# A change to a kernel

A Trainium2 kernel in raw Bass. Each change is traced through the code before it is run; then its result is given, and at the end why.

## The inputs

From the reference program:

~~~python
kernel_name = 'mk_xattn_ffn_d4_seqx_r8_9af2fc'
~~~

The reference program's inputs, by name, type and shape:

~~~text
x: float32 [16, 256, 128]
ctx_512: float32 [16, 1601, 64]
L0_xattn_Wk: float32 [128, 128]
L0_xattn_bk: float32 [128]
L0_xattn_Wq: float32 [128, 128]
L0_xattn_bq: float32 [128]
L0_xattn_Wv: float32 [128, 128]
L0_xattn_bv: float32 [128]
L0_xattn_Wck: float32 [64, 128]
L0_xattn_bck: float32 [128]
L0_xattn_Wcq: float32 [128, 128]
L0_xattn_bcq: float32 [128]
L0_xattn_Wcv: float32 [64, 128]
L0_xattn_bcv: float32 [128]
L0_xattn_Wp: float32 [128, 128]
L0_xattn_bp: float32 [128]
L0_ffn_hasher_w: float32 [32, 128]
L0_ffn_keys: float32 [32, 32]
L0_ffn_values_down: float32 [32, 128, 32]
L0_ffn_values_up: float32 [32, 32, 128]
L0_ffn_scale: float32 [1]
L1_xattn_Wq: float32 [128, 128]
L1_xattn_Wkv: float32 [256, 64]
L1_xattn_Wo: float32 [128, 128]
L1_ffn_w1: float32 [512, 128]
L1_ffn_conv_w: float32 [512, 1, 3]
L1_ffn_conv_b: float32 [512]
L1_ffn_w2: float32 [128, 512]
L2_xattn_ln1_g: float32 [128]
L2_xattn_ln1_b: float32 [128]
L2_xattn_ln2_g: float32 [128]
L2_xattn_ln2_b: float32 [128]
L2_xattn_a1_wq: float32 [16, 128, 32]
L2_xattn_a1_wk: float32 [16, 128, 32]
L2_xattn_a1_wv: float32 [16, 128, 32]
L2_xattn_a1_li1_w: float32 [512, 128]
L2_xattn_a1_li1_b: float32 [128]
L2_xattn_a1_lnx_g: float32 [128]
L2_xattn_a1_lnx_b: float32 [128]
L2_xattn_a1_lny_g: float32 [128]
L2_xattn_a1_lny_b: float32 [128]
L2_xattn_a1_ln3_g: float32 [128]
L2_xattn_a1_ln3_b: float32 [128]
L2_xattn_a1_li2_w: float32 [128, 512]
L2_xattn_a1_li2_b: float32 [512]
L2_xattn_a1_li3_w: float32 [512, 128]
L2_xattn_a1_li3_b: float32 [128]
L2_xattn_a2_wq: float32 [16, 128, 32]
L2_xattn_a2_wk: float32 [16, 64, 32]
L2_xattn_a2_wv: float32 [16, 64, 32]
L2_xattn_a2_li1_w: float32 [512, 128]
L2_xattn_a2_li1_b: float32 [128]
L2_xattn_a2_lnx_g: float32 [128]
L2_xattn_a2_lnx_b: float32 [128]
L2_xattn_a2_lny_g: float32 [64]
L2_xattn_a2_lny_b: float32 [64]
L2_xattn_a2_ln3_g: float32 [128]
L2_xattn_a2_ln3_b: float32 [128]
L2_xattn_a2_li2_w: float32 [128, 512]
L2_xattn_a2_li2_b: float32 [512]
L2_xattn_a2_li3_w: float32 [512, 128]
L2_xattn_a2_li3_b: float32 [128]
L2_ffn_Wg: float32 [8, 128]
L2_ffn_ln_scale: float32 [8, 128]
L2_ffn_ln_bias: float32 [8, 128]
L2_ffn_W1: float32 [8, 128, 32]
L2_ffn_b1: float32 [8, 32]
L2_ffn_W2: float32 [8, 32, 128]
L2_ffn_b2: float32 [8, 128]
L3_xattn_Wq: float32 [128, 128]
L3_xattn_bq: float32 [128]
L3_xattn_Wk: float32 [64, 128]
L3_xattn_bk: float32 [128]
L3_xattn_Wv: float32 [64, 128]
L3_xattn_bv: float32 [128]
L3_xattn_Wo: float32 [128, 128]
L3_xattn_bo: float32 [128]
L3_ffn_Wg: float32 [16, 128]
L3_ffn_We_gate: float32 [16, 64, 128]
L3_ffn_We_up: float32 [16, 64, 128]
L3_ffn_We_down: float32 [16, 128, 64]
L3_ffn_Ws_gate: float32 [256, 128]
L3_ffn_Ws_up: float32 [256, 128]
L3_ffn_Ws_down: float32 [128, 256]
L3_ffn_Wsg: float32 [1, 128]
~~~

## The kernel

This version passes the check below. Parts that the changes do not touch are left out, as marked.

~~~python
from contextlib import ExitStack
import concourse.bass as bass
from concourse import mybir
F32 = mybir.dt.float32
BF16 = mybir.dt.bfloat16
U32 = mybir.dt.uint32
ALU = mybir.AluOpType
ACT = mybir.ActivationFunctionType
AX = mybir.AxisListType
P = 128
BATCH, TOK, C, CC, NKEY = 16, 256, 128, 64, 1601
HEADS = 16
QUADS = HEADS // 4
# ... lines 14 to 18 left out
K_PART = (0, 0, 0, 1, 1, 2)
Q_PART = (0, 1, 2, 0, 1, 0)
SLOTS = len(K_PART)
MAXROW = P - 1
V8 = 9
P_BUFS = 5
LAG = 2
LAG8 = 3
# ... lines 27 to 61 left out
        self.nc, self.ctx, self.stage = nc, ctx, stage
    def __call__(self, name, shape, dt=F32):
        return self.ctx.enter_context(self.nc.sbuf_tensor(f"{self.stage}_{name}", shape, dt))
def load_weights(nc, ctx, stage, pairs, prepare=None):
# ... lines 66 to 79 left out
def ln_stats(dve, S, L, tiles, rows=None):
    for t, x in enumerate(tiles):
        ins = dve.bn_stats(L.st[0:x.shape[0], t, :], x)
    L.chain(ins)
    for t, x in enumerate(tiles):
        ins = dve.bn_aggr(L.mv[0:x.shape[0], t, :], L.st[0:x.shape[0], t, :])
# ... lines 86 to 109 left out
        self.chain, self.count = chain, 0
class Source:
    def __init__(self, nk, mask, idx0, unit0, quad0):
        self.nk, self.mask = nk, mask
        self.tiles, self.chunks = key_tiles(nk), key_chunks(nk)
        self.T = len(self.tiles)
# ... lines 116 to 120 left out
    def schedule(self):
        last_unit, turn = (self.T - 4, self.T - 2) if self.T > 4 else (0, self.T - 1)
        steps = [(g, t) for g in range(QUADS) for t in range(self.T)]
        plan = [("unit", 0, k) for k in range(self.NU)] + [("turn", 0, 0)]
# ... lines 125 to 139 left out
    for nk, mask in specs:
# ... lines 141 to 144 left out
def core_pe(pe, S, A, s):
    def unit(g, k):
        u = s.unit0 + g * s.NU + k
        qt, h, c = s.unit(k)
        c0, n = s.chunks[c]
# ... lines 150 to 155 left out
    def turn(g):
        pe.wait_ge(S["max_rows"], s.quad0 + g + 1)
        for qt in range(QT):
            ins = pe.transpose(A.bank[2][0:4, qt * P:(qt + 1) * P], A.negmax[:, qt, :], A.ident[:, :])
        ins.then_inc(S["max_turned"], 1)
    def scores(g, t):
# ... lines 162 to 166 left out
        for h in range(4):
            k0, n = s.tiles[t]
            ins = A.scores(pe, A.S4[0:n, i % 2, h % 2, h // 2 * TOK:(h // 2 + 1) * TOK], s, g, h, k0, n)
        ins.then_inc(S["scores"], 1)
    def pv(g, t):
# ... lines 172 to 175 left out
        A.pv(pe, s, g, t, i % P_BUFS).then_inc(S["pv"], 1)
    for what, g, j in s.schedule():
        {"unit": unit, "turn": lambda g, _: turn(g), "scores": scores, "pv": pv}[what](g, j)
def core_act(act, S, A, s):
    for what, g, t in s.schedule():
        i = s.idx0 + g * s.T + t
        if what == "scores":
            act.wait_ge(S["scores"], i + 1)
            if i >= P_BUFS:
                act.wait_ge(S["pv"], i - P_BUFS + 1)
# ... lines 186 to 188 left out
        if what == "pv" and t == s.T - 1:
            act.wait_ge(S["pv"], i + 1)
            A.take_out(act, s.quad0 + g).then_inc(S["heads_out"], 1)
def core_pool(pool, S, A, s):
    for g in range(QUADS):
        for t in range(s.T):
            i = s.idx0 + g * s.T + t
            k0, n = s.tiles[t]
# ... lines 197 to 201 left out
            if s.mask == "causal":
                pool.affine_select(out=pr, in_=pr, pattern=[[0, 4], [1, TOK]], compare_op=ALU.is_ge, fill=0.0,
                                   base=-k0, channel_multiplier=-1).then_inc(S["masked"], 1)
                pool.wait_ge(S["masked"], i + 1)
            if s.mask == "after":
                pool.affine_select(out=A.kept[0:n, b, :], in_=pr, pattern=[[0, 4], [-1, TOK]], compare_op=ALU.is_gt,
                                   fill=0.0, base=k0, channel_multiplier=1).then_inc(S["masked"], 1)
# ... lines 209 to 211 left out
def core_dve(dve, S, A, s, chain):
    for what, g, k in s.schedule():
        if what == "unit":
            u = s.unit0 + g * s.NU + k
            qt, h, c = s.unit(k)
            n = s.chunks[c][1]
            dve.wait_ge(S["max_scores"], u + 1)
            if s.mask == "causal":
                if u:
                    dve.wait_ge(S["max_taken"], u)
                dve.tensor_tensor_reduce(A.junk[:, 0:n], A.bank[2 + u % 2][:, 0:n], A.past[:, qt, :], 1.0, -3.0e38,
                                         ALU.add, ALU.max, A.unit_max[:, qt, h, c:c + 1]).then_inc(S["max_taken"], 1)
# ... lines 224 to 234 left out
def tail_pe(pe, S, A, n):
    for k in range(n):
        if k == 0:
            pe.wait_ge(S["heads_out"], A.quads)
# ... lines 239 to 243 left out
    for qt in range(QT):
# ... lines 245 to 247 left out
    ins.then_inc(S["proj"], 1)
def tail_dve(dve, S, A, n):
    for k in range(n):
        dve.wait_ge(S["sums_wide"], k + 1)
        inv = A.inv[:, k % 2, :]
        dve.reciprocal(inv, A.S4[0:A.rows, k % 4 // 2, k % 2, :]).then_inc(S["sums_inv"], 1)
# ... lines 254 to 256 left out
    dve.wait_ge(S["proj"], 1)
class Core:
    def __init__(self, G, sb, scale, bufs=P_BUFS, split=True):
        self.S4, self.bank, self.ident = G.S4, G.bank, G.ident
        self.scale = scale
        self.probs = sb("probs", [P, bufs, 4 * TOK])
        self.rest = sb("rest", [P, bufs, 4 * TOK], BF16) if split else None
        self.unit_max = sb("unit_max", [P, QT, 4, 4])
        self.negmax = sb("negmax", [P, QT, 4])
        self.negmax_row = sb("negmax_row", [4, 2, TOK], BF16)
    def high(self, t, b, n):
        return t[0:n, b, :].bitcast(BF16)[:, 1::2]
    @staticmethod
    def place(h):
        return slice(h % 2 * 512 + h // 2 * TOK, h % 2 * 512 + (h // 2 + 1) * TOK)
PIECES = 4
class Ev:
    def __init__(self, kind, s=None, g=0, t=0, i=0, k=0, nxt=False, job=None, src=0, j=0, c=0, part=0, quad=0, r=0):
# ... lines 275 to 281 stand in the diff
    steps = [(s, g, t) for s in sources for g in range(QUADS) for t in range(s.T)]
    end = len(steps)
    at, units_at = {}, {}
    def put(n, kind, **k):
        at.setdefault(n, []).append(Ev(kind, **k))
# ... lines 287 to 289 left out
    free = cross.T * (QUADS - 1) - SPACE8
# ... lines 291 to 295 left out
    for s, g, nxt, start, stop in windows:
        n_units = cross.UNITS if s is cross else s.NU
        for k in range(n_units):
            n = start + k * (stop - start) // n_units
            ahead = n < 0
            if (with_next if ahead or nxt else with_core):
                units_at.setdefault(n + end * ahead, []).append(
                    Ev("unit", s=s, g=g, k=k, nxt=nxt or ahead, r=int(k == n_units - 1)))
        if with_next if nxt else with_core:
# ... lines 305 to 314 stand in the diff
        put(5, "x_turned")
# ... lines 316 to 332 stand in the diff
        done = sum(s.T for s in sources for g in range(QUADS) if sources.index(s) * QUADS + g <= quad)
# ... lines 334 to 360 stand in the diff
            e.of_row = by_row[a]
            by_row[a] += 1
            u += 1
        if e.kind in SIDE8:
            e.n = n
# ... lines 366 to 372 stand in the diff
            turns[e.s, e.g, e.nxt] = q
# ... lines 374 to 379 stand in the diff
        super().__init__(nk, mask, 0, 0, 0)
        self.full = nk // 512
        self.chunks = [(512 * c, min(512, nk - 512 * c)) for c in range((nk + 511) // 512)]
# ... lines 383 to 391 left out
def attention8(nc, G, stage, x_in, x_out, w, with_self):
    sources = [Source8(NKEY, None)] + [Source8(TOK, "causal")] * with_self
    ns = len(sources)
# ... lines 395 to 410 stand in the diff
        x_res, res = sb("x_res", [P, QT, C]), sb("res", [P, QT, C])
        xn = sb("xn", [P, QT, C])
# ... lines 413 to 420 stand in the diff
        inv = sb("inv1", [P, 4, QT, 1])
        attn = sb("attn", [P, QT, C])
        more = sb("more", [P, 4, QT, 8])
# ... lines 424 to 431 left out
        turned = {n: sb(f"{n}_by_dim", list(w[n].shape)) for n in names_w if n[0:2] in ("wq", "wk")}
        wq, wk = ([turned[f"{n}_{x}"] for x in "cs"[0:ns]] for n in ("wq", "wk"))
        wv, bq, bk, bv = ([W_sb[f"{n}_{x}"] for x in "cs"[0:ns]] for n in ("wv", "bq", "bk", "bv"))
        score_bank = [G.S4[:, 0, 0, :], G.S4[:, 0, 1, :], G.S4[:, 1, 0, :]]
        max_bank = [G.S4[:, 1, 1, :], G.bank[2][:, :], G.bank[3][:, :]]
        out_bank, side_bank = G.bank[0], G.bank[1]
        S = Sems(nc, ctx, stage, ["x_in", "ctx_in", "ahead_in", "x_res_in", "ln_done", "side_ps", "side_done", "part0", "left",
                                  "part1", "part2", "parts_out", "stacked", "max_in0", "max_in1", "max_scores0", "max_scores1",
# ... lines 440 to 449 stand in the diff
            L.prepare(pool, chain)
        load_weights(nc, ctx, stage, [(W_sb[n][...], w[n]) for n in names_w + names_b], prepare)
        s_bias = ctx.enter_context(nc.semaphore(f"{stage}_bias"))
# ... lines 453 to 475 left out
        def rows(a, depth):
            return slice(64 * a, 64 * a + depth)
        def keys_of(s, qt, c):
            c0, n = s.chunks[c]
# ... lines 480 to 484 left out
        def piece(j):
            return slice(*cross.chunks[j][0:1], sum(cross.chunks[j])) if j < n_pieces - 1 else slice(NKEY, W)
        def idx(e):
            return sources.index(e.s)
        def quad_of(e):
            return idx(e) * QUADS + e.g
# ... lines 491 to 494 left out
        def seg_sync(sp, plan, n_turns, p, prev, cur, nxt, ahead):
            if prev is None and cur is None:
                sp.dma_start(ctxT[1 - p][:, :], G.ctxT[nxt]).then_inc(S["ctx_in"], 16)
                sp.dma_start(x_sb[1 - p][:, :, :], x_in[nxt].rearrange("(t p) c -> p t c", p=P)).then_inc(S["x_in"], 16)
            if prev is not None:
                sp.dma_start(x_res[:, :, :], x_in[prev].rearrange("(t p) c -> p t c", p=P)).then_inc(S["x_res_in"], 16)
            for e in plan:
                if e.kind == "write_k":
# ... lines 503 to 532 stand in the diff
                    sp.dma_start(x_out[prev].rearrange("(t p) c -> p t c", p=P), res[:, :, :]).then_inc(S["x_out"], 16)
            for k in range(min(n_turns, 2)):
                sp.wait_ge(S[f"max_in{k}"], rows_in(n_turns - 1 - (n_turns - 1 - k) % 2))
            if ahead is not None:
# ... lines 537 to 539 left out
            S.next_iteration(sp)
        def seg_pe(pe, plan, n_turns, p, prev, cur, nxt, ahead):
            for e in plan:
# ... lines 543 to 549 stand in the diff
                    bank, c0 = max_bank[e.u % 3], q_col[idx(e)]
                    if is_tail(e):
                        for t in range(QT):
# ... lines 553 to 566 stand in the diff
                    k0 += k_col[idx(e)]
                    if e.i >= 1:
                        pe.wait_ge(S["probs"], 2 * e.i - 1)
                    if e.turn is not None:
                        pe.wait_ge(S[f"max_in{e.turn % 2}"], rows_in(e.turn))
                    q0, c0 = first_query(e.s, e.t), q_col[idx(e)]
# ... lines 573 to 594 stand in the diff
                if e.kind in SIDE8:
                    if e.n >= 1:
                        pe.wait_ge(S["side_done"], e.n)
# ... lines 598 to 601 left out
                    if e.kind == "k_cross":
                        if prev is None and cur is None:
                            pe.wait_ge(S["ctx_in"], 16)
                        c0, n = cross.chunks[e.c]
                        ins = pe.matmul(side_bank[:, 0:n], wk[0][:, :], ctxT[1 - p][:, c0:c0 + n], start=True, stop=True)
                    if e.kind == "v_cross":
                        for t in range(4 * e.j, min(4 * e.j + 4, cross.T)):
                            k0, n = cross.tiles[t]
                            ins = pe.matmul(side_bank[0:n, t % 4 * P:(t % 4 + 1) * P], ctxT[1 - p][:, k0:k0 + n], wv[0][:, :],
                                            start=True, stop=True)
                    if e.kind == "x_turned":
                        pe.wait_ge(S["ln_done"], 1)
                        for t in range(QT):
# ... lines 615 to 621 stand in the diff
                        for t in range(QT):
# ... lines 623 to 630 stand in the diff
                        for t in range(QT):
                            ins = pe.transpose(side_bank[:, t * P:(t + 1) * P], attn[:, t, :], A.ident[:, :])
                    if e.kind == "proj":
                        for t in range(QT):
                            ins = pe.matmul(side_bank[:, t * C:(t + 1) * C], attnT[:, t * P:(t + 1) * P], W_sb["w_plain"][:, :],
                                            start=True, stop=True)
                    ins.then_inc(S["side_ps"], 1)
# ... lines 638 to 647 stand in the diff
                        act.activation(by_pair(A.probs[0:n, b, a * 512:(a + 1) * 512])[:, :, q0:TOK],
# ... lines 649 to 655 stand in the diff
                    if e.kind == "turn":
                        if e.q >= 2:
                            act.wait_ge(S[f"max_in{e.q % 2}"], rows_in(e.q - 2))
                        ins = act.activation(A.negmax_row[0:4, e.q % 2, :], side_bank[0:4, 0:TOK], ACT.Copy)
# ... lines 660 to 666 stand in the diff
                        n = cross.tiles[t1 - 1][1]
                        ins = act.activation(v_sb[1 - p][0][0:n, t0:t1, :, 0:8].rearrange("p t h d -> p (t h) d"),
                                             side_bank[0:n, 0:(t1 - t0) * P].rearrange("p (k d) -> p k d", d=8), ACT.Copy)
                    if e.kind == "x_turned":
                        ins = act.activation(xnT[:, :], side_bank[:, 0:TOK], ACT.Copy)
                    if e.kind == "heads_turned":
# ... lines 673 to 694 stand in the diff
            for e in plan:
                if e.kind == "unit":
                    qt, j, a, c = e.s.unit8(e.k)
# ... lines 698 to 729 left out
                if e.kind == "quad_out":
                    i, g = e.quad // QUADS, e.quad % QUADS
                    dve.wait_ge(S["side_ps"], e.n + 1)
                    got = side_bank[:, 0:TOK].rearrange("p (t h k) -> p h t k", t=QT, h=4)
# ... lines 734 to 740 left out
                    ins.then_inc(S["side_done"], 1)
                    dve.wait_ge(S["side_done"], e.n + 1)
                if e.kind == "proj":
# ... lines 744 to 748 left out
                    ins = dve.tensor_tensor(res[:, :, :].rearrange("p t c -> p (t c)"), side_bank[:, 0:TOK],
                                            x_res[:, :, :].rearrange("p t c -> p (t c)"), ALU.add)
                    ins.then_inc(S["side_done"], 1)
            S.end_iteration(dve, "dve")
# ... lines 753 to 759 stand in the diff
                        q0 = first_query(s, e.t)
                        some = A.probs[0:n, b, :].rearrange("p (h q) -> p h q", q=TOK)[:, :, q0:q0 + P]
                        pool.affine_select(out=some, in_=some, pattern=[[0, 4], [1, P]], compare_op=ALU.is_ge, fill=0.0,
                                           base=q0 - k0, channel_multiplier=-1).then_inc(S["masked"], 1)
                        pool.wait_ge(S["masked"], i + 1 - cross.T * QUADS)
# ... lines 765 to 780 stand in the diff
                plan, n_turns = schedule8(sources, prev is not None, cur is not None, nxt is not None)
                seg(eng, plan, n_turns, p, prev, cur, nxt, ahead)
            run(1, None, None, 0, 1)
# ... lines 784 to 809 left out
def attention32(nc, G, stage, x_in, x1_out, x_out, w, own_keys):
    nk, cy = (TOK, C) if own_keys else (NKEY, CC)
    s, = make_sources([(nk, "after" if own_keys else None)])
    with ExitStack() as ctx:
        sb = Mem(nc, ctx, stage)
        A = Core(G, sb, D32 ** -0.5)
        A.rows = V_COLS
        A.heads, A.inv = sb("heads", [V_COLS, HEADS, TOK]), sb("inv", [V_COLS, 2, 2 * TOK])
        A.quads, A.spread = QUADS, G.spread32
# ... lines 819 to 831 left out
        A.negmax_row = sb("negmax_rows", [P, 2, TOK], BF16)
# ... lines 833 to 840 left out
        S = Sems(nc, ctx, stage, ["x_in", "ctx_in", "x1", "x1_out", "xn", "yn", "ring_ps", "ring", "v_ps", "v_left",
                                  "v_mid", "v_parts", "qk_b", "res", "x_out", "dve_own"] + LN_SEMS + CORE_SEMS)
# ... lines 843 to 852 left out
        load_weights(nc, ctx, stage, [(W_sb[n][...], w[n]) for n in names_w] + [(row_of_f[:, :, :], G.row_of)], prepare)
# ... lines 854 to 857 left out
        A.w_out = lambda k: W_sb["w_out"][:, k, :]
        A.q_max = lambda s, g, h, qt: q_b[:, g, h, qt * P:(qt + 1) * P]
        A.k_max = lambda s, g, h, c0, n: k_b[:, g, c0:c0 + n]
        A.wait_max = lambda pe, quad: pe.wait_ge(S["max_ready"], quad + 1)
# ... lines 862 to 864 left out
        def wait_out(pe, quad):
            if quad >= 1:
                pe.wait_ge(S["heads_out"], quad)
        def pv(pe, s, g, t, b):
            n = s.tiles[t][1]
            for h in range(4):
                out = A.bank[h % 2][0:V_COLS, h // 2 * TOK:(h // 2 + 1) * TOK]
                v, last = v_parts[0:n, t, 4 * g + h, :], t == s.T - 1
# ... lines 873 to 889 left out
        A.scores, A.wait_out, A.pv, A.take_out = scores, wait_out, pv, take_out
# ... lines 891 to 897 left out
        with nc.Block() as block:
# ... lines 899 to 916 left out
            def _(pe):
                with pe.Fori(0, BATCH) as b:
                    if not own_keys:
                        pe.wait_ge(S["yn"], 1)
                    for i, (what, g, c) in enumerate(ring):
# ... lines 922 to 926 left out
                        if what == "ctx":
                            for t in range(g, c):
                                k0, n = s.tiles[t]
# ... lines 930 to 937 left out
                        if what == "k":
                            c0, n = s.chunks[c]
# ... lines 940 to 954 left out
            def _(act):
                with act.Fori(0, BATCH) as b:
                    for i, (what, g, c) in enumerate(ring):
                        bank = ring_bank[i % 4]
                        act.wait_ge(S["ring_ps"], i + 1)
                        if what == "ctx":
                            k0 = g * P
# ... lines 962 to 1035 left out
            def _(pool):
                with pool.Fori(0, BATCH) as b:
# ... lines 1038 to 1043 left out
                    for t, (_, n) in enumerate(s.tiles):
# ... lines 1045 to 1047 left out
                        pool.tensor_copy(second, left).then_inc(S["v_mid"], 1)
# ... lines 1049 to 1063 left out
    T, n_chunks = s.T, len(s.chunks)
    steps = [(g, t) for g in range(QUADS) for t in range(T)] if with_core else []
    end = len(steps)
    at = {}
    def put(n, kind, **k):
        at.setdefault(n, []).append(Ev(kind, s=s, **k))
# ... lines 1070 to 1082 left out
    for r, (quad, start, w0, w1) in enumerate(prep):
# ... lines 1084 to 1103 left out
    for quad in range(QUADS if with_core else 0):
# ... lines 1105 to 1109 left out
    plan = []
# ... lines 1111 to 1126 left out
        if e.kind in RING32:
            e.n = k
            k += 1
        if e.kind in ("q", "k", "v"):
# ... lines 1131 to 1136 left out
def cross32(nc, G, stage, x_in, x_out, w):
    s, = make_sources([(NKEY, None)])
    T = s.T
    W = TOK + NKEY
# ... lines 1141 to 1143 left out
    parts_dram = nc.dram_tensor(f"{stage}_parts_dram", [3, P, W], BF16, kind="Internal").ap()
    STACKED = 16 * 2 * 2 * 3
    with ExitStack() as ctx:
        sb = Mem(nc, ctx, stage)
        A = Core(G, sb, D32 ** -0.5, P_BUFS32)
# ... lines 1149 to 1154 left out
        k_stack = [[sb(f"k_stack{p}{m}", [P, 4, NKEY], BF16) for m in range(2)] for p in range(2)]
        q_stack = [[sb(f"q_stack{p}{m}", [P, 4, TOK], BF16) for m in range(2)] for p in range(2)]
        v_parts = [sb(f"v_parts{p}", [P, T, 4, 3, V32], BF16) for p in range(2)]
        others = sb("others", [P, 2, W], BF16)
        left = sb("left", [P, W])
# ... lines 1160 to 1167 left out
        out_bank, ring_bank = G.bank[0:2], G.bank[2:4]
        S = Sems(nc, ctx, stage, ["x_in", "ctx_in", "x_res_in", "ln_done", "ln_stats", "ring_ps", "ring_done0", "ring_done1", "first",
                                  "q_max", "max_rows", "turned", "max_in0", "max_in1", "part1", "part2", "parts_out", "stacked",
                                  "v_second", "v_third", "scores", "probs", "rest", "rest_dve", "pv", "taken", "heads_ok",
                                  "heads_in", "res", "x_out", "dve_own"] + LN_SEMS)
# ... lines 1173 to 1183 left out
        load_weights(nc, ctx, stage, [(W_sb[n][...], w[n]) for n in names_w], prepare)
# ... lines 1185 to 1191 left out
        def piece(j):
            return slice(W * j // PIECES, W * (j + 1) // PIECES)
# ... lines 1194 to 1203 left out
        def seg_sync(sp, plan, n_prep, cur, nxt):
            if cur is not None:
                sp.dma_start(x_res[:, :, :], x_in[cur].rearrange("(t p) c -> p t c", p=P)).then_inc(S["x_res_in"], 16)
            if nxt is not None:
                full = NKEY // P * P
                sp.dma_start(x_sb[:, :, :], x_in[nxt].rearrange("(t p) c -> p t c", p=P)).then_inc(S["x_in"], 16)
                sp.dma_start(ctx_sb[:, 0:NKEY // P, :],
                             G.ctx[nxt, 0:full].rearrange("(t p) c -> p t c", p=P)).then_inc(S["ctx_in"], 16)
# ... lines 1212 to 1493 left out
                    pool.tensor_tensor(others[:, 1, c], left[:, c], others[:, 0, c], ALU.subtract).then_inc(S["part2"], 1)
# ... lines 1495 to 1551 left out
        ins = pe.transpose(bank[0:tile.shape[1], t * P:(t + 1) * P], tile, ident[:, :])
# ... lines 1553 to 1556 left out
        sb = Mem(nc, ctx, stage)
# ... lines 1558 to 1564 left out
        S = Sems(nc, ctx, stage, ["xo_in", "skip_in", "add_in", "xn", "xnT_ps", "nT", "h_ps", "h", "y_ps", "res",
                                  "x_out", "dve_own"] + LN_SEMS)
        load_weights(nc, ctx, stage, [(W_sb[n][...], w[n]) for n in names_w], L.prepare)
# ... lines 1568 to 1652 left out
        sb = Mem(nc, ctx, stage)
# ... lines 1654 to 1675 left out
        S = Sems(nc, ctx, stage, ["x_in", "z", "xh", "zT_ps", "zT", "hash_ps", "hash", "logits_ps", "logits", "best", "weight",
                                  "gates", "gT_ps", "gT", "up_ps", "act", "h", "y_ps", "res", "x_out",
                                  "dve_own"] + LN_SEMS)
        load_weights(nc, ctx, stage, [(W_sb[n][...], w[n]) for n in names_w], L.prepare)
# ... lines 1680 to 1862 left out
        sb = Mem(nc, ctx, stage)
# ... lines 1864 to 1875 left out
        S = Sems(nc, ctx, stage, ["x_in", "z", "zT_ps", "zT", "h_ps", "hp", "cv", "sT", "st_ps", "s_tok", "sq", "sqT_ps",
                                  "sqT", "y_ps", "res", "x_out", "dve_own"] + LN_SEMS)
# ... lines 1878 to 1881 left out
        load_weights(nc, ctx, stage, [(W_sb[n][...], w[n]) for n in W_sb], prepare)
# ... lines 1883 to 2011 left out
        return nc.dram_tensor(f"{name}_dram", [BATCH, TOK, C], F32, kind="Internal").ap()
# ... lines 2013 to 2027 left out
def program(nc, d, out):
    with ExitStack() as ctx:
        G = Globals()
        G.S4 = ctx.enter_context(nc.psum_tensor("scores_ps", [P, 2, 2, 512], F32))
        G.bank = [ctx.enter_context(nc.psum_tensor(f"bank{i}", [P, 512], F32)) for i in range(4)]
        sb = Mem(nc, ctx, "shared")
        G.ident = sb("ident", [P, P])
        G.spread32 = sb("spread32", [97, 97])
        G.past = sb("past", [P, QT, TOK])
        load_weights(nc, ctx, "shared", [(G.ident[:, :], d["ident"]),
                                         (G.spread32[:, :], d["spread32"]), (G.past[:, :, :], d["past"])])
        G.ctxT, G.ctx = d["ctxT"], d["ctx_512"]
        G.row_of = d["row_of"]
# ... lines 2041 to 2072 left out
    for stage, pre in (("own_", "L2_xattn_a1_"), ("cross_", "L2_xattn_a2_")):
# ... lines 2074 to 2076 left out
        for part in range(3):
# ... lines 2078 to 2128 left out
~~~

## The check

Each version is built for the chip and then run in the instruction-level simulator with its race detector on. The run must end, and the outputs must be finite and agree with the reference within bounds. A version can fail by a data race, a semaphore race, a deadlock, NaN or inf, wrong values, a read of memory that it has not written, or a refusal by the build. The simulator fills memory that was never written with NaN and refuses most reads of bytes that still belong to an earlier tile.

## Change 1, to the kernel above

~~~diff
--- before.py
+++ after.py
@@ -275,7 +275,8 @@
         self.kind, self.s, self.g, self.t, self.i, self.k, self.nxt = kind, s, g, t, i, k, nxt
         self.job, self.src, self.j, self.c, self.part, self.quad, self.r = job, src, j, c, part, quad, r
 SPACE8 = 4
-TAIL_OF8 = {False: {"heads_turned": 6, "proj": 8}, True: {"heads_turned": 9, "proj": 11}}
+BUFS8 = 4
+TAIL_OF8 = {False: {"quad_out": 6, "heads_turned": 8, "proj": 10}, True: {"heads_turned": 9, "proj": 11}}
 SIDE8 = ("turn", "k_cross", "v_cross", "x_turned", "q", "k_own", "v_own", "quad_out", "heads_turned", "proj")
 def schedule8(sources, with_tail, with_core, with_next):
     cross, own = sources[0], sources[1:]
@@ -305,10 +306,8 @@
             put(stop, "turn", s=s, g=g, nxt=nxt)
     if with_next:
         for c in range(len(cross.chunks)):
-            put(c, "k_cross", c=c)
-            put(c + 1, "left", j=c)
-            put(c + 3, "part1", j=c)
-            put(c + 4, "part2", j=c)
+            put(2 * c, "k_cross", c=c)
+            put(2 * c + 1, "split", j=c)
         put(1, "ln_stats")
         put(2, "ln_rstd")
         put(4, "ln_apply")
@@ -316,17 +315,14 @@
         put(7, "q")
         if own:
             put(8, "k_own")
-        last = len(cross.chunks)
-        put(9, "left", j=last)
-        put(11, "part1", j=last)
-        put(12, "part2", j=last)
-        for part, n in enumerate((4, 7, 8)):
-            put(n, "write_k", part=part)
-        for part, n in enumerate((9, 12, 13)):
-            put(n, "write_q", part=part)
+        put(9, "split", j=len(cross.chunks))
+        for part in range(3):
+            put(10, "write_k", part=part)
+        for part in range(3):
+            put(11, "write_q", part=part)
         put(20, "stack")
         for j in range((cross.T + 3) // 4):
-            put(11 + 2 * j, "v_cross", j=j)
+            put(12 + 2 * j, "v_cross", j=j)
         if own:
             put(20, "v_own")
     for quad in range(QUADS * len(sources)):
@@ -334,27 +330,32 @@
         n = done + LAG8 + 2
         late = n >= end
         if with_tail if late else with_core:
-            put(4 + n - end - LAG8 - 2 if late and not own else n - late * end, "quad_out", quad=quad, nxt=late)
+            put(TAIL_OF8[False]["quad_out"] if late and not own else n - late * end, "quad_out", quad=quad, nxt=late)
     if with_tail:
-        for job, n in TAIL_OF8[bool(own)].items():
-            put(n, job)
+        for job in ("heads_turned", "proj"):
+            put(TAIL_OF8[bool(own)][job], job)
     plan = []
-    for n in range(max([end - 1] * with_core + list(at) + list(units_at)) + 1):
+    for n in range(max([end - 1] * with_core + [LAG8 - 1] + list(at) + list(units_at)) + 1):
         units = units_at.get(n, [])
         plan += units[0:1]
         if with_core and n < end:
             plan.append(Ev("scores", s=steps[n][0], g=steps[n][1], t=steps[n][2], i=n))
         plan += units[1:2]
-        if with_core and LAG8 <= n < end:
-            i = n - LAG8
+        i = n - LAG8
+        if with_core and LAG8 <= n < end or with_tail and n < LAG8:
             plan.append(Ev("pv", s=steps[i][0], g=steps[i][1], t=steps[i][2], i=i))
         plan += units[2:] + at.get(n, [])
-        if with_core and n == end - 1:
-            for i in range(end - LAG8, end):
-                plan.append(Ev("pv", s=steps[i][0], g=steps[i][1], t=steps[i][2], i=i))
     turns, projected, n, u, q = {}, {}, 0, 0, 0
     by_row = [0, 0]
+    pv_of, taken = {}, {}
     for e in plan:
+        if e.kind == "pv":
+            e.taken = len(taken)
+            e.pv = pv_of[e.i] = len(pv_of) + 1
+            if e.t == e.s.T - 1:
+                taken[sources.index(e.s) * QUADS + e.g, e.i < 0] = len(taken) + 1
+        if e.kind == "quad_out":
+            e.taken = taken.get((e.quad, e.nxt), 0)
         if e.kind == "unit":
             a = e.s.row_tile(e.k)
             e.u, e.last = u, e.r == 1
@@ -366,7 +367,7 @@
             n += 1
             if e.kind in ("k_cross", "q", "k_own"):
                 projected[e.c if e.kind == "k_cross" else len(cross.chunks)] = n
-        if e.kind == "left":
+        if e.kind == "split":
             e.after = projected[e.j]
         if e.kind == "turn":
             e.q = q
@@ -374,6 +375,7 @@
             q += 1
         if e.kind == "scores":
             e.turn = turns.get((e.s, e.g, False)) if e.t == 0 else None
+            e.free = pv_of.get(e.i - BUFS8)
     return plan, q
 class Source8(Source):
     def __init__(self, nk, mask):
@@ -395,16 +397,15 @@
     cross = sources[0]
     KW = sum(s.nk for s in sources)
     k_col = [sum(s.nk for s in sources[:i]) for i in range(ns)]
-    q_col = [i * TOK for i in range(ns)]
+    q_col = [KW + i * TOK for i in range(ns)]
     W = KW + ns * TOK
     n_quads = QUADS * ns
     n_pieces = len(cross.chunks) + 1
     tail_keys = NKEY - 512 * cross.full
-    k_dram = nc.dram_tensor(f"{stage}_k_dram", [SLOTS, P, KW], BF16, kind="Internal").ap()
-    q_dram = nc.dram_tensor(f"{stage}_q_dram", [SLOTS, P, ns * TOK], BF16, kind="Internal").ap()
+    stack_dram = nc.dram_tensor(f"{stage}_stack_dram", [SLOTS, P, W], BF16, kind="Internal").ap()
     with ExitStack() as ctx:
         sb = Mem(nc, ctx, stage)
-        A = Core(G, sb, 8 ** -0.5, split=False)
+        A = Core(G, sb, 8 ** -0.5, BUFS8, split=False)
         unit_max = sb("unit_max2", [P, 2, QT, 4, 4])
         x_sb = [sb(f"x{p}", [P, QT, C]) for p in range(2)]
         ctxT = [sb(f"ctxT{p}", [CC, NKEY]) for p in range(2)]
@@ -413,8 +414,7 @@
         xnT = sb("xnT", [C, TOK])
         qk = sb("qk", [P, W])
         parts = sb("parts", [P, 3, W], BF16)
-        k_stack = [sb(f"k_stack{p}", [P, HEADS // 2, KW], BF16) for p in range(2)]
-        q_stack = [sb(f"q_stack{p}", [P, HEADS // 2, ns * TOK], BF16) for p in range(2)]
+        stack = [sb(f"stack{p}", [P, HEADS // 2, W], BF16) for p in range(2)]
         v_sb = [[sb(f"v_sb{i}{p}", [P, s.T, HEADS, V8]) for i, s in enumerate(sources)] for p in range(2)]
         junk = sb("junk", [P, 2, TOK]) if with_self else None
         out_sb = sb("out_sb", [P, n_quads, TOK])
@@ -440,10 +440,10 @@
                                   "max_taken", "max_rows", "scores0", "scores1", "probs", "masked", "pv", "heads_out",
                                   "x_out", "dve_own"] + LN_SEMS)
         def prepare(pool, chain):
-            for ks, qs in zip(k_stack, q_stack):
-                chain(pool.memset(qs[:, :, :], 0.0))
-                chain(pool.memset(ks[32:64, :, :], 1.0))
-                chain(pool.memset(ks[96:P, :, :], 1.0))
+            for s in stack:
+                chain(pool.memset(s[:, :, KW:W], 0.0))
+                for a in range(2):
+                    chain(pool.memset(s[64 * a + 32:64 * a + 64, :, 0:KW], 1.0))
             for vs in v_sb:
                 for v in vs:
                     chain(pool.memset(v[:, :, :, :], 1.0))
@@ -503,30 +503,22 @@
                     sp.wait_ge(S[f"part{e.part}"], n_pieces - 1)
                     for slot in range(SLOTS):
                         if K_PART[slot] == e.part:
-                            sp.dma_start(k_dram[slot][:, 0:NKEY], parts[:, e.part, 0:NKEY]).then_inc(S["parts_out"], 16)
+                            sp.dma_start(stack_dram[slot][:, 0:NKEY], parts[:, e.part, 0:NKEY]).then_inc(S["parts_out"], 16)
                 if e.kind == "write_q":
                     sp.wait_ge(S[f"part{e.part}"], n_pieces)
                     for slot in range(SLOTS):
                         if Q_PART[slot] == e.part:
-                            sp.dma_start(q_dram[slot], parts[:, e.part, KW:W]).then_inc(S["parts_out"], 16)
+                            sp.dma_start(stack_dram[slot][:, KW:W], parts[:, e.part, KW:W]).then_inc(S["parts_out"], 16)
                         if with_self and K_PART[slot] == e.part:
-                            sp.dma_start(k_dram[slot][:, NKEY:KW], parts[:, e.part, NKEY:KW]).then_inc(S["parts_out"], 16)
+                            sp.dma_start(stack_dram[slot][:, NKEY:KW], parts[:, e.part, NKEY:KW]).then_inc(S["parts_out"], 16)
                     if e.part == 2 and ahead is not None:
                         sp.dma_start(ctxT[p][:, :], G.ctxT[ahead]).then_inc(S["ahead_in"], 16)
                         sp.dma_start(x_sb[p][:, :, :], x_in[ahead].rearrange("(t p) c -> p t c", p=P)).then_inc(S["ahead_in"], 16)
-                if e.kind == "stack":
-                    sp.wait_ge(S["parts_out"], 16 * SLOTS * (2 + with_self))
-                    for a in range(2):
-                        k_src, q_src = (m.rearrange("s (d j a) n -> a (s d) j n", j=8, a=2)[a] for m in (k_dram, q_dram))
-                        sp.dma_start(k_stack[1 - p][64 * a:64 * a + 48, :, :], k_src).then_inc(S["stacked"], 16)
-                        sp.dma_start(q_stack[1 - p][64 * a:64 * a + 48, :, :], q_src).then_inc(S["stacked"], 16)
                 if e.kind == "turn":
                     sp.wait_ge(S["side_done"], e.n + 1)
-                    if e.nxt:
-                        sp.wait_ge(S["stacked"], 64)
                     c0 = q_col[idx(e)]
                     for a in range(2):
-                        sp.dma_start(q_stack[1 - p if e.nxt else p][64 * a + 63:64 * a + 64, 2 * e.g:2 * e.g + 2, c0:c0 + TOK],
+                        sp.dma_start(stack[1 - p if e.nxt else p][64 * a + 63:64 * a + 64, 2 * e.g:2 * e.g + 2, c0:c0 + TOK],
                                      A.negmax_row[2 * a:2 * a + 2, e.q % 2, :]).then_inc(S[f"max_in{e.q % 2}"], 16)
                 if e.kind == "proj":
                     sp.wait_ge(S["side_done"], e.n + 1)
@@ -543,7 +535,7 @@
                 if e.kind == "unit":
                     b = 1 - p if e.nxt else p
                     if e.nxt and e.g == 0 and e.k == 0:
-                        pe.wait_ge(S["stacked"], 64)
+                        pe.wait_ge(S["stacked"], 32)
                     if e.u >= 3:
                         pe.wait_ge(S["max_taken"], e.u - 2)
                     qt, j, a, c = e.s.unit8(e.k)
@@ -553,14 +545,14 @@
                             for j in range(2):
                                 o = (2 * t + j) * tail_keys
                                 ins = pe.matmul(bank[:, o:o + tail_keys],
-                                                q_stack[b][rows(a, 63), 2 * e.g + j, c0 + t * P:c0 + (t + 1) * P],
-                                                k_stack[b][rows(a, 63), 2 * e.g + j, NKEY - tail_keys:NKEY],
+                                                stack[b][rows(a, 63), 2 * e.g + j, c0 + t * P:c0 + (t + 1) * P],
+                                                stack[b][rows(a, 63), 2 * e.g + j, NKEY - tail_keys:NKEY],
                                                 start=True, stop=True)
                     else:
                         k0, n = keys_of(e.s, qt, c)
                         k0 += k_col[idx(e)]
-                        ins = pe.matmul(bank[:, 0:n], q_stack[b][rows(a, 63), 2 * e.g + j, c0 + qt * P:c0 + (qt + 1) * P],
-                                        k_stack[b][rows(a, 63), 2 * e.g + j, k0:k0 + n], start=True, stop=True)
+                        ins = pe.matmul(bank[:, 0:n], stack[b][rows(a, 63), 2 * e.g + j, c0 + qt * P:c0 + (qt + 1) * P],
+                                        stack[b][rows(a, 63), 2 * e.g + j, k0:k0 + n], start=True, stop=True)
                     ins.then_inc(S[f"max_scores{a}"], 1)
                 if e.kind == "scores":
                     k0, n = e.s.tiles[e.t]
@@ -573,22 +565,23 @@
                     for j in range(2):
                         for a in range(2):
                             ins = pe.matmul(score_bank[(2 * e.i + a) % 3][0:n, j * TOK + q0:(j + 1) * TOK],
-                                            k_stack[p][rows(a, 64), 2 * e.g + j, k0:k0 + n],
-                                            q_stack[p][rows(a, 64), 2 * e.g + j, c0 + q0:c0 + TOK], start=True, stop=True)
+                                            stack[p][rows(a, 64), 2 * e.g + j, k0:k0 + n],
+                                            stack[p][rows(a, 64), 2 * e.g + j, c0 + q0:c0 + TOK], start=True, stop=True)
                             if j == 1:
                                 ins.then_inc(S[f"scores{a}"], 1)
                 if e.kind == "pv":
-                    n, b = e.s.tiles[e.t][1], e.i % P_BUFS
-                    if e.s.mask:
+                    n, b = e.s.tiles[e.t][1], e.i % BUFS8
+                    v = v_sb[p if e.i >= 0 else 1 - p][idx(e)]
+                    if e.i >= 0 and e.s.mask:
                         pe.wait_ge(S["masked"], e.i + 1 - cross.T * QUADS)
-                    else:
+                    elif e.i >= 0:
                         pe.wait_ge(S["probs"], 2 * e.i + 2)
-                    if e.t == 0 and quad_of(e) >= 1:
-                        pe.wait_ge(S["heads_out"], quad_of(e))
+                    if e.t == 0 and e.taken >= 1:
+                        pe.wait_ge(S["heads_out"], e.taken)
                     q0 = first_query(e.s, e.t)
                     for h in range(4):
                         o = (h % 2 * 2 + h // 2) * TOK
-                        ins = pe.matmul(out_bank[32 * h:32 * h + V8, q0:TOK], v_sb[p][idx(e)][0:n, e.t, 4 * e.g + h, :],
+                        ins = pe.matmul(out_bank[32 * h:32 * h + V8, q0:TOK], v[0:n, e.t, 4 * e.g + h, :],
                                         A.probs[0:n, b, o + q0:o + TOK], start=(e.t == 0), stop=(e.t == e.s.T - 1),
                                         skip_group_check=True)
                     ins.then_inc(S["pv"], 1)
@@ -615,7 +608,7 @@
                             ins = pe.transpose(side_bank[:, t * P:(t + 1) * P], xn[:, t, :], A.ident[:, :])
                     if e.kind == "q":
                         for i in range(ns):
-                            ins = pe.matmul(side_bank[:, q_col[i]:q_col[i] + TOK], wq[i][:, :], xnT[:, :], start=True, stop=True)
+                            ins = pe.matmul(side_bank[:, i * TOK:(i + 1) * TOK], wq[i][:, :], xnT[:, :], start=True, stop=True)
                     if e.kind == "k_own":
                         ins = pe.matmul(side_bank[:, 0:TOK], wk[1][:, :], xnT[:, :], start=True, stop=True)
                     if e.kind == "v_own":
@@ -623,8 +616,8 @@
                             ins = pe.matmul(side_bank[:, t * P:(t + 1) * P], xnT[:, t * P:(t + 1) * P], wv[1][:, :],
                                             start=True, stop=True)
                     if e.kind == "quad_out":
-                        if not e.nxt:
-                            pe.wait_ge(S["heads_out"], e.quad + 1)
+                        if e.taken:
+                            pe.wait_ge(S["heads_out"], e.taken)
                         for t in range(QT):
                             ins = pe.transpose(side_bank[:, t * P:(t + 1) * P], out_sb[:, e.quad, t * P:(t + 1) * P], A.ident[:, :])
                     if e.kind == "heads_turned":
@@ -638,10 +631,15 @@
             S.end_iteration(pe, "pe")
         def seg_act(act, plan, n_turns, p, prev, cur, nxt, ahead):
             for e in plan:
+                if e.kind == "stack":
+                    act.wait_ge(S["parts_out"], 16 * SLOTS * (2 + with_self))
+                    for a in range(2):
+                        act.dma_start(stack[1 - p][64 * a:64 * a + 48, :, :],
+                                      stack_dram.rearrange("s (d j a) n -> a (s d) j n", j=8, a=2)[a]).then_inc(S["stacked"], 16)
                 if e.kind == "scores":
-                    n, b = e.s.tiles[e.t][1], e.i % P_BUFS
-                    if e.i >= P_BUFS:
-                        act.wait_ge(S["pv"], e.i - P_BUFS + 1)
+                    n, b = e.s.tiles[e.t][1], e.i % BUFS8
+                    if e.free:
+                        act.wait_ge(S["pv"], e.free)
                     q0 = first_query(e.s, e.t)
                     for a in range(2):
                         act.wait_ge(S[f"scores{a}"], e.i + 1)
@@ -649,7 +647,7 @@
                                        by_pair(score_bank[(2 * e.i + a) % 3][0:n, :])[:, :, q0:TOK],
                                        ACT.Exp, scale=A.scale).then_inc(S["probs"], 1)
                 if e.kind == "pv" and e.t == e.s.T - 1:
-                    act.wait_ge(S["pv"], e.i + 1)
+                    act.wait_ge(S["pv"], e.pv)
                     act.activation(out_sb[:, quad_of(e), :], out_bank[:, 0:TOK], ACT.Copy).then_inc(S["heads_out"], 1)
                 if e.kind in SIDE8 and e.kind not in ("quad_out", "proj"):
                     act.wait_ge(S["side_ps"], e.n + 1)
@@ -660,7 +658,6 @@
                     if e.kind == "k_cross":
                         c = piece(e.c)
                         n = c.stop - c.start
-                        act.activation(parts[:, 0, c], side_bank[:, 0:n], ACT.Identity, bias=bk[0][:, 0:1]).then_inc(S["part0"], 1)
                         ins = act.activation(qk[:, c], side_bank[:, 0:n], ACT.Identity, bias=bk[0][:, 0:1])
                     if e.kind == "v_cross":
                         t0, t1 = 4 * e.j, min(4 * e.j + 4, cross.T)
@@ -673,22 +670,14 @@
                         ins = act.activation(attnT[:, :], side_bank[:, 0:TOK], ACT.Copy)
                     if e.kind == "q":
                         for i in range(ns):
-                            cols, got = slice(KW + q_col[i], KW + q_col[i] + TOK), side_bank[:, q_col[i]:q_col[i] + TOK]
-                            ins = act.activation(parts[:, 0, cols], got, ACT.Identity, bias=bq[i][:, 0:1])
-                            if i == ns - 1 and not with_self:
-                                ins.then_inc(S["part0"], 1)
-                            ins = act.activation(qk[:, cols], got, ACT.Identity, bias=bq[i][:, 0:1])
+                            ins = act.activation(qk[:, q_col[i]:q_col[i] + TOK], side_bank[:, i * TOK:(i + 1) * TOK],
+                                                 ACT.Identity, bias=bq[i][:, 0:1])
                     if e.kind == "k_own":
-                        act.activation(parts[:, 0, NKEY:KW], side_bank[:, 0:TOK], ACT.Identity,
-                                       bias=bk[1][:, 0:1]).then_inc(S["part0"], 1)
                         ins = act.activation(qk[:, NKEY:KW], side_bank[:, 0:TOK], ACT.Identity, bias=bk[1][:, 0:1])
                     if e.kind == "v_own":
                         ins = act.activation(v_sb[1 - p][1][:, :, :, 0:8].rearrange("p t h d -> p (t h) d"),
                                              side_bank[:, 0:TOK].rearrange("p (k d) -> p k d", d=8), ACT.Copy)
                     ins.then_inc(S["side_done"], 1)
-                if e.kind == "part1":
-                    act.wait_ge(S["left"], e.j + 1)
-                    act.activation(parts[:, 1, piece(e.j)], qk[:, piece(e.j)], ACT.Copy).then_inc(S["part1"], 1)
             S.end_iteration(act, "act")
         def seg_dve(dve, plan, n_turns, p, prev, cur, nxt, ahead):
             chain = Chain(dve, S["dve_own"])
@@ -753,7 +742,7 @@
         def seg_pool(pool, plan, n_turns, p, prev, cur, nxt, ahead):
             for e in plan:
                 if e.kind == "scores":
-                    s, b, i = e.s, e.i % P_BUFS, e.i
+                    s, b, i = e.s, e.i % BUFS8, e.i
                     k0, n = s.tiles[e.t]
                     if s.mask:
                         pool.wait_ge(S["probs"], 2 * i + 2)
@@ -765,16 +754,16 @@
                 if e.kind == "ln_rstd":
                     ln_rstd(pool, S, L, 0, QT)
                     pool.wait_ge(S["ln_rstd"], 1)
-                if e.kind == "left":
+                if e.kind == "split":
                     c = piece(e.j)
                     pool.wait_ge(S["side_done"], e.after)
+                    pool.tensor_copy(parts[:, 0, c], qk[:, c]).then_inc(S["part0"], 1)
+                    pool.wait_ge(S["part0"], e.j + 1)
                     pool.tensor_tensor(qk[:, c], qk[:, c], parts[:, 0, c], ALU.subtract).then_inc(S["left"], 1)
                     pool.wait_ge(S["left"], e.j + 1)
-                if e.kind == "part2":
+                    pool.tensor_copy(parts[:, 1, c], qk[:, c]).then_inc(S["part1"], 1)
                     pool.wait_ge(S["part1"], e.j + 1)
-                    c = piece(e.j)
                     pool.tensor_tensor(parts[:, 2, c], qk[:, c], parts[:, 1, c], ALU.subtract).then_inc(S["part2"], 1)
-                    pool.wait_ge(S["part2"], e.j + 1)
             S.end_iteration(pool, "pool")
         def batches(eng, seg):
             def run(p, prev, cur, nxt, ahead):
~~~

### Trace

1. Hunks in order.
- `TAIL_OF8` gains `quad_out` at 6, `heads_turned` 8, `proj` 10 for the case without own keys; `BUFS8 = 4` appears.
- `k_cross` sits at 2c and one `split` at 2c+1 replaces `left`/`part1`/`part2`. Writes go to n=10 and 11, `v_cross` to 12+2j.
- The last three `pv` move to the next segment with negative `i`. New fields are `taken`, `pv`, `free`.
- `q_col` starts at `KW`. `stack_dram` and `stack` replace the k and q pairs, memsets follow, and probs has 4 buffers.
- SP loses the stacking and its `stacked` wait. ACT issues two DMAs, and PE waits for 32.
- PE, ACT and Pool use `BUFS8`, `e.free`, `e.pv`, `e.taken`. ACT drops its bf16 writes of `parts[:, 0]` and its `part1` copy; Pool does all the splitting.

2. Constants. NKEY=1601 gives T=13 and chunks of 512, 512, 512, 65, so `n_pieces`=5. Without own keys `end`=52, KW=1601, W=1857. With own keys `end`=60, KW=1857, W=2369.

3. Do the negative `pv` read the right slot? `i = n - LAG8` gives -3, -2, -1 at n=0, 1, 2. `steps[-3]` is step 49 or 57. `-3 % 4` is 1, and 49 % 4 = 57 % 4 = 1; the others give 2 and 3. Both 52 and 60 are multiples of 4, so the slots agree. The core segment issues `pv` for n<end, thus up to i=end-4, so every step is multiplied exactly once. In the prologue both flags are false and nothing is appended.

4. Which V? `v_sb[p if e.i >= 0 else 1 - p]`: the parity alternates, so the previous segment's current buffer is now 1-p. The same buffer is refilled by `v_cross` from n=12 or, with own keys, by `v_own` at n=20. ACT writes it only after `act.wait_ge(S["side_ps"], e.n + 1)`, and that increment sits on a PE matmul issued after the three `pv`. The Trainium skill's tensor-engine page says matmuls complete in program order, so the overwrite is ordered.

5. Could a probs slot be overwritten too early? `scores` i=1 targets slot 1: `pv_of.get(-3)` is 1 and ACT waits `pv`≥1. i=2 waits 2, i=3 waits 3, i=4 waits `pv_of[0]`=4, whose matmul is at n=3. A middle trip, i=30, waits for `pv` of 26, issued at n=29. The last, i=51, waits for 47, issued at n=50. i=0 has `free` None and reuses the slot of step end-4, multiplied in the previous segment; that rests on the segment boundary.
In a core segment without a tail the counts start at `pv` 0 =1 and `pv_of.get(-3)` is None, correct because nothing was stored.

6. What does the boundary guarantee? `pe.wait_ge(S["probs"], ...)` is skipped for i<0, and the last three exps' increments are observed by no wait in their segment. The body of `end_iteration` is left out. The earlier printed code already leaned on it: the late `quad_out` had `if not e.nxt` around its `heads_out` wait, so ACT's final `out_sb` copy was ordered only by the boundary. That supports completion for ACT. The unobserved last `pv` on PE rests on the same helper; its body is unseen and this stays the residual risk.

7. Accumulation over the boundary. Without own keys the tiles are t=10, 11, 12 of g=3; with own keys they are (g2,t1), (g3,t0), (g3,t1). `start` is only at t==0, and `out_bank` is bank 0, which no other printed matmul of this stage uses. The has_written bits therefore survive. The zero regions for h=0..3 are separate quadrants.

8. Counting `heads_out` with own keys: `pv` -3 ends quad 6, so `taken`=1. -2 is t=0 and waits for 1. -1 makes 2. `pv` 0 at n=3 waits for 2. `quad_out` 5 lands at 61-60=1 with `taken.get((5, True), 0)`=0; its copy was made last segment. Quad 6 at n=3 waits 1, quad 7 at n=5 waits 2. `heads_turned` at 9 is later.
Without own keys: `pv` -1 gives 1, `quad_out` 3 at n=6 waits 1, then 8 and 10. Current quad 0 arrives at n=18, after the tail has used `attn`. ACT's `act.wait_ge(S["pv"], e.pv)` uses ordinal 3 for -1 and 1 for -3, matching the increments.

9. The split on Pool. j=0 waits `side_done` ≥ `projected[0]`; `k_cross` 0 is at n=0 and the split at 1, so the key exists. Then copy to part 0, `wait_ge(part0, 1)`, subtract, `wait_ge(left, 1)`, copy to part 1, `wait_ge(part1, 1)`, subtract into part 2. Each dependent pair has its wait. The removed final `part2` wait guarded no later piece, since columns differ, and SP observes `part2`≥4 before `write_k` and `part2`≥5 before `write_q`. j=4 at n=9 follows q (7) and `k_own` (8). All operands are SBUF, so Pool may touch them. Values equal the former ones: bf16 of the same biased fp32.

10. Is `qk` written before being read? `k_cross` fills 0:1601. q fills from `q_col`=KW, and `k_own` fills 1601:1857 in the self case. `piece(4)` spans NKEY:W, all covered. In the side bank q goes to `i * TOK`, at most 512 columns, one bank.

11. DRAM and stack. `write_k` needs 4 pieces, `write_q` 5. The writes cover 0:NKEY, KW:W and NKEY:KW, giving 12 or 18 DMAs, that is 192 or 288, matching `16 * SLOTS * (2 + with_self)`. The rearranged (s d) has d step 16W, count 8, and s step 128W, so it merges to 48 rows. The destination is [48, 8, W] with equal shape. Two DMAs make `stacked` 32.
Memsets put ones on rows 32:64 and 96:128 of K columns, zeros on all q columns; rows 0:48 and 64:112 come from the DMA. Row 63 of q comes from the turn. Each byte read has a writer, and total stack bytes are unchanged while probs shrinks.

12. SP's `stacked` wait for next turns is gone. Does the turn race with the stack DMA? Rows 63 and 127 are disjoint from 0:48 and 64:112. The turn follows `side_done`, a transpose of maxima, and units that PE started after `stacked`≥32.

13. Can ACT's new wait deadlock? ACT reaches `stack` at n=20. `parts_out` needs SP at 11, which needs Pool's split at 9, which needs ACT's side copies up to 8, all earlier in ACT's order. SP's earlier turns need only earlier `side_done`.
A second cycle would need PE to wait for `stacked` before ACT's step 20 while ACT waits for PE's scores. The window table is left out; `free` = 39-4 = 35 and negative starts wrapped by `end` suggest next units late in the segment. No printed line places one before 20.

14. Pool's order: split 0, `ln_rstd` at 2, split 1 at 3. `x_turned` at 5 needs LN, and split 0 needs only `k_cross` 0. No loop closes. The early reload of `ctxT[p]` at 11 touches the buffer the previous segment read; this segment reads 1-p.

15. Weighing. No fault was found. The riskiest new access is the read of `A.probs` and `v_sb[1 - p]` by `pv` with i<0: the overwrite is closed by `act.wait_ge(S["pv"], e.free)` and the `side_ps` wait, the producer of the last probabilities by the unseen `end_iteration`. Unseen too is the unit window against ACT's stack wait. The forecast is a pass.

Verdict before the run: it passes the check (chance of passing: 82 in 100).

### Result

The version passed the check. It also gave the right result on a Trainium2 chip.

## Why change 1 passed

A near version failed with a semaphore race:

~~~text
SemaphoreRace: Pool (I-11264) drains, which waits for semaphore $115 a0_max_in0 to reach 160, the software DGE's count for the DMAs it queued on it, but the semaphore is at 128 after being decremented or cleared without a dma_reset: on hardware Pool is still waiting (dma_reset the semaphore before clearing it).
~~~

From that version to this one (the hunks that bear on the fault; 10 others are left out):

~~~diff
--- before.py
+++ after.py
@@ -506,21 +504,21 @@
                     for slot in range(SLOTS):
                         if K_PART[slot] == e.part:
-                            sp.dma_start(k_dram[slot][:, 0:NKEY], parts[:, e.part, 0:NKEY]).then_inc(S["parts_out"], 16)
+                            sp.dma_start(stack_dram[slot][:, 0:NKEY], parts[:, e.part, 0:NKEY]).then_inc(S["parts_out"], 16)
                 if e.kind == "write_q":
                     sp.wait_ge(S[f"part{e.part}"], n_pieces)
                     for slot in range(SLOTS):
                         if Q_PART[slot] == e.part:
-                            sp.dma_start(q_dram[slot], parts[:, e.part, KW:W]).then_inc(S["parts_out"], 16)
+                            sp.dma_start(stack_dram[slot][:, KW:W], parts[:, e.part, KW:W]).then_inc(S["parts_out"], 16)
                         if with_self and K_PART[slot] == e.part:
-                            sp.dma_start(k_dram[slot][:, NKEY:KW], parts[:, e.part, NKEY:KW]).then_inc(S["parts_out"], 16)
+                            sp.dma_start(stack_dram[slot][:, NKEY:KW], parts[:, e.part, NKEY:KW]).then_inc(S["parts_out"], 16)
                     if e.part == 2 and ahead is not None:
                         sp.dma_start(ctxT[p][:, :], G.ctxT[ahead]).then_inc(S["ahead_in"], 16)
                         sp.dma_start(x_sb[p][:, :, :], x_in[ahead].rearrange("(t p) c -> p t c", p=P)).then_inc(S["ahead_in"], 16)
-                if e.kind == "stack":
-                    sp.wait_ge(S["parts_out"], 16 * SLOTS * (2 + with_self))
+                if e.kind == "turn":
+                    sp.wait_ge(S["side_done"], e.n + 1)
+                    c0 = q_col[idx(e)]
                     for a in range(2):
-                        k_src, q_src = (m.rearrange("s (d j a) n -> a (s d) j n", j=8, a=2)[a] for m in (k_dram, q_dram))
-                        sp.dma_start(k_stack[1 - p][64 * a:64 * a + 48, :, :], k_src).then_inc(S["stacked"], 16)
-                        sp.dma_start(q_stack[1 - p][64 * a:64 * a + 48, :, :], q_src).then_inc(S["stacked"], 16)
+                        sp.dma_start(stack[1 - p if e.nxt else p][64 * a + 63:64 * a + 64, 2 * e.g:2 * e.g + 2, c0:c0 + TOK],
+                                     A.negmax_row[2 * a:2 * a + 2, e.q % 2, :]).then_inc(S[f"max_in{e.q % 2}"], 16)
                 if e.kind == "proj":
                     sp.wait_ge(S["side_done"], e.n + 1)
@@ -739,10 +742,4 @@
         def seg_pool(pool, plan, n_turns, p, prev, cur, nxt, ahead):
             for e in plan:
-                if e.kind == "turn":
-                    pool.wait_ge(S["side_done"], e.n + 1)
-                    c0 = q_col[idx(e)]
-                    for a in range(2):
-                        pool.dma_start(q_stack[1 - p if e.nxt else p][64 * a + 63:64 * a + 64, 2 * e.g:2 * e.g + 2, c0:c0 + TOK],
-                                       A.negmax_row[2 * a:2 * a + 2, e.q % 2, :]).then_inc(S[f"max_in{e.q % 2}"], 16)
                 if e.kind == "scores":
                     s, b, i = e.s, e.i % BUFS8, e.i
~~~

A segment's last three `pv` now run in the next one, so old probabilities and V must outlive the boundary. The slots agree because `end` is 52 or 60, a multiple of 4. ACT refills slots 1 to 3 only after `act.wait_ge(S["pv"], e.free)` with 1, 2, 3. The old V is refilled after a later PE matmul raises `side_ps`. That all engines finish a segment before semaphores restart rests on `end_iteration` and `next_iteration`, whose bodies are left out.

The near version shows another condition. Its Pool issued the turn DMAs with `pool.dma_start(...)` on `S[f"max_in{e.q % 2}"]`. Each turn adds 2 × 16 = 32. The message has `a0_max_in0` at 128, four turns, where the software DGE expects 160, five turns. One earlier turn was likely counted and then cleared at a segment boundary. The rule comes from the message: when a semaphore of Pool-queued DMAs is cleared between segments that use it, `dma_reset` it before clearing it. The passing version issues these copies with `sp.dma_start`, and its stacking copies with `act.dma_start`. The DMA page puts SP and ACT on hardware descriptor generation, so the software DGE holds no count for `max_in0`. The merged stack buffer and the move of the stacking DMAs to ACT have no part in the message.

The trace in hindsight. Steps 3 to 5 decided it: slots, V parity and `free` values recount correctly. Step 6 is false for the stage with own keys: "observed by no wait in their segment". There Pool runs `pool.wait_ge(S["probs"], 2 * i + 2)` for masked steps, which reaches 120 at i=59. Without own keys they are too wide as well: PE's `pe.wait_ge(S["probs"], 2 * e.i - 1)` reaches 101 at i=51, which observes both exps of step 49 and the first of step 50. Only the last three increments, 102 to 104, are observed by no printed wait there. Step 6 rests on the unseen `end_iteration`, and step 13 on the unseen window table; the pass settles both doubts for the simulator, and the chip run gave the right result. Step 12 dealt with the removed `stacked` wait but did not ask which engine queues the turn DMAs, the point on which the near version failed.

To carry over. When DMAs on a semaphore that is cleared each segment are issued from Pool or moved between Pool and SP or ACT, check whether the software DGE keeps a count for it that needs a `dma_reset` before the clear.
